# A change to a kernel

A Trainium2 kernel in raw Bass. Each change is traced through the code before it is run; then its result is given, and at the end why.

## The inputs

From the reference program:

~~~python
kernel_name = 'mk_gnn_resnorm_d1_gnn_r32_89f8e5'
_drawn_inputs = setup_inputs
def setup_inputs(seed: int=0):
    np.random.seed(seed)
    _w = jnp.asarray
    def _rec_inputs():
        import jax
        import jax.numpy as jnp
        _gk = jax.random.key(seed)
        x = -0.0002117 + 1 * jax.random.normal(jax.random.fold_in(_gk, 1), (10000, 512), jnp.float32)
        src = jax.random.randint(jax.random.fold_in(_gk, 2), (10000,), 0, 10000, jnp.int32)
        dst = jnp.minimum((10000 * jax.random.uniform(jax.random.fold_in(_gk, 3), (10000,)) ** 2.0).astype(jnp.int32), 9999)
        _o = jnp.argsort(dst, stable=True)
        src = src[_o]
        dst = dst[_o]
        return (x, src, dst)
    x, src, dst = _rec_inputs()
    def _L0_gnn_setup():
        import jax, jax.numpy as jnp
        import numpy as np
        from functools import partial
        N_NODES = 50000
        N_EDGES = 5000
        D = 512
        N_LAYERS = 8
        LN_EPS = 1e-05
        def _layer_norm(x, g, b):
            mu = jnp.mean(x, axis=-1, keepdims=True)
            var = jnp.mean(jnp.square(x - mu), axis=-1, keepdims=True)
            return (x - mu) * jax.lax.rsqrt(var + LN_EPS) * g + b
        key = jax.random.key(seed)
        ks = jax.random.split(key, 4)
        features = jax.random.normal(ks[0], (N_NODES, D), dtype=jnp.float32)
        src = jax.random.randint(ks[1], (N_EDGES,), 0, N_NODES, dtype=jnp.int64)
        dst = jax.random.randint(ks[2], (N_EDGES,), 0, N_NODES, dtype=jnp.int64)
        Ws = jax.random.normal(ks[3], (N_LAYERS, D, D), dtype=jnp.float32) * (1.0 / np.sqrt(D))
        bs = jnp.zeros((N_LAYERS, D), dtype=jnp.float32)
        ln_g = jnp.ones((N_LAYERS, D), dtype=jnp.float32)
        ln_b = jnp.zeros((N_LAYERS, D), dtype=jnp.float32)
        return {'features': features, 'src': src, 'dst': dst, 'Ws': Ws, 'bs': bs, 'ln_g': ln_g, 'ln_b': ln_b}
    _L0_gnn_all = _L0_gnn_setup()
    _L0_gnn_in = {k: v for k, v in _L0_gnn_all.items() if k in ('Ws', 'bs', 'ln_g', 'ln_b')}
    del _L0_gnn_all
    return {'x': x, 'src': src, 'dst': dst, 'L0_gnn_Ws': _L0_gnn_in['Ws'], 'L0_gnn_bs': _L0_gnn_in['bs'], 'L0_gnn_ln_g': _L0_gnn_in['ln_g'], 'L0_gnn_ln_b': _L0_gnn_in['ln_b']}
def setup_inputs(seed=0):
    import zlib
    import numpy as np
    out = dict(_drawn_inputs(seed))
    spreads = {'L0_gnn_bs': (0.0, 0.1), 'L0_gnn_ln_g': (1.0, 0.2), 'L0_gnn_ln_b': (0.0, 0.1)}
    factors = {}
    for name, (base, spread) in spreads.items():
        noise = np.random.default_rng([zlib.crc32(name.encode()), seed]).standard_normal(out[name].shape)
        drawn = base * np.exp(spread * noise) if base else spread * noise
        out[name] = jnp.asarray(drawn.astype(out[name].dtype))
    for name, factor in factors.items():
        out[name] = (out[name] * factor).astype(out[name].dtype)
    return out
~~~

## The kernel

This version passes the check below. Parts that the changes do not touch are left out, as marked.

~~~python
import concourse.bass as bass
from concourse import mybir
from contextlib import ExitStack
N = 10000
E = 10000
D = 512
LAYERS = 8
EPS = 1e-5
P = 128
KB = D // P
ET = P - 1
NE = 80
NR = 80
PADDED = NR * P
GS = 5
SC = 8
RUN = 32
RUNS = 3
CR = RUN * P
UN = 2 * GS
# ... lines 21 to 28 left out
ROWS = PADDED + 1024
NT = NE + UN
TRIO = 3
# ... lines 32 to 44 left out
LC = LAYERS - 1
FAC_STEPS = 8
KINDS = 5
# ... lines 48 to 62 left out
def build(nc, x, src, dst, dst_prev, dst_row, Ws, bs, ln_g, ln_b, out):
    hbufs = [nc.dram_tensor(f"h_rows{i}", (ROWS, D), f32).ap() for i in range(2)]
    rank_d = nc.dram_tensor("node_rows", (P, NR), i32).ap()
    coef_d = nc.dram_tensor("row_factors", (KINDS, LC, SLACK + RUNS * CR), f32).ap()
    vec_d = nc.dram_tensor("row_vectors", (LAYERS, 2 * KINDS, D), f32).ap()
    abc_d = nc.dram_tensor("variance_terms", (LC, 3), f32).ap()
    outs_d = nc.dram_tensor("out_degrees", (PADDED, COLS), f32).ap()
    ctx = ExitStack()
    with ctx:
        def sb(n, s, d=f32):
            return ctx.enter_context(nc.sbuf_tensor(n, s, d))
        def sem(n):
            return ctx.enter_context(nc.semaphore(n))
        agg_t = sb("agg_t", [P, KB, PADDED])
        with nc.sbuf_tensor("dst_low_digits", [P, (NE - HT) // G, P, G], bf16) as kept_digits:
            dst_lo_a = kept_digits
        w_all = sb("w_all", [P, 2, KB, D], f32r)
        w_hi, w_lo = w_all[:, 0, :, :], w_all[:, 1, :, :]
        w_raw = sb("w_raw", [P, 2, D])
        b_rows = sb("b_rows", [P, D], f32r)
        b_raw = w_raw
        with nc.sbuf_tensor("rows", [P, UN, D], f32) as gathered:
# ... lines 85 to 94 stand in the diff
        co_fac_t = sb("constant_factors", [P, TRIO, P], f32r)
        iota = sb("iota", [P, P])
        ones_w = sb("ones_w", [P, P], f32r)
        negm = sb("negm", [2, 1])
        idx = sb("idx", [P, 2, NT + UN], i32)
        idx_now, idx_h = idx[:, 0, :], idx[:, 1, :]
        idx_f = idx[:, 0, 0:NR]
        by_tile = sb("by_tile", [P, 2, NT + AHEAD])
        wgt, rel = by_tile[:, 0, :], by_tile[:, 1, :]
        q0 = sb("q0", [1, NT], i32)
        lay_t = sb("lay_t", [1, LAYERS], i32)
        at_t = sb("at_t", [1, 6], i32)
        slot = sb("slot", [P, UN + 2], i32)
        quads_t = slot[0:1, UN:UN + 2]
        small = sb("small", [P, 25])
        stats = small[:, 0:12].rearrange("p (a b) -> p a b", b=6)
        mv = small[:, 12:16].rearrange("p (a b) -> p a b", b=2)
        var, rstd, mhalf, zcol = small[:, 16:18], small[:, 18:20], small[:, 20:21], small[:, 21:25]
        ps_g = ctx.enter_context(nc.psum_tensor("ps_a", [P, GS, KB, P], f32))
        ps_a = [ps_g[:, i, :, :] for i in range(GS)]
        ps_y = [ctx.enter_context(nc.psum_tensor(f"ps_y{i}", [P, D], f32)) for i in range(2)]
        ps_z = ctx.enter_context(nc.psum_tensor("ps_z", [P, D], f32))
        ps_l = [ps_g[:, 2 * i:2 * i + 2, :, :].rearrange("p a k n -> p (a k n)") for i in range(2)]
# ... lines 118 to 124 stand in the diff
        def view(flat, shape, d):
            if d is not f32:
                flat = flat.bitcast(d)
            if len(shape) == 3:
                flat = flat.rearrange("p (a b) -> p a b", b=shape[2])
            if len(shape) == 4:
                flat = flat.rearrange("p (a b c) -> p a b c", b=shape[2], c=shape[3])
            if len(shape) == 5:
                flat = flat.rearrange("p (a b c d) -> p a b c d", b=shape[2], c=shape[3], d=shape[4])
            return flat
        def words(shape, d):
            size = 1
            for n in shape[1:]:
                size *= n
            return size * (2 if d is bf16 else 4) // 4
        def part(shape, d=f32):
            n = words(shape, d)
            flat = agg_t[:, :, :].rearrange("p k n -> p (k n)")[0:shape[0], Space.at:Space.at + n]
            Space.at += n
            return view(flat, shape, d)
        def lent(home, at, shape, d=f32):
            return view(home[0:shape[0], at:at + words(shape, d)], shape, d)
        w_raw_f = w_raw[:, :, :].rearrange("p a n -> p (a n)")
        rows_f = rows[:, :, :].rearrange("p a n -> p (a n)")
# ... lines 149 to 153 left out
        ramp = lent(w_raw_f, 0, [P, P, G], bf16)
        zero_row = part([P, D])
# ... lines 156 to 165 left out
        ones_r = lent(rows_f, 0, [P, NC * P])
        outs, ins = part([NR, P]), part([NR, P])
        outs_c = lent(rows_f, NC * P, [NR, P, COLS])
        w_ring = [rows[:, 6 + n, :] for n in range(4)]
# ... lines 170 to 173 left out
        only, mixed, plain = part([NR, P]), part([NR, P]), part([NR, P])
# ... lines 175 to 178 left out
        before = part([NR, NC])
# ... lines 180 to 184 left out
        dtab = lent(rows_f, NC * P + P * COLS, [P, NE, COLS])
# ... lines 186 to 199 left out
        p_b, p_g, p_z = [part([LC, D]) for _ in range(3)]
        Space.at = spot
        Space.at = spot - 2 * words([P, 2, CE], bf16)
        v_hi = part([LC, 3, D], f32r)
        Space.at = spot
        v_lo = lent(rows_f, NC * P, [LC, 3, D], f32r)
        c_cols = part([P, KB, LC * 9])
        b_stats, b_mv, b_var, b_rstd = part([LC, 6]), part([LC, 2]), part([LC, 1]), part([LC, 1])
        u_stats, u_mv = part([LC, 3, 6]), part([LC, 3, 2])
        abc = part([LC, 3])
# ... lines 210 to 221 left out
        after, Space.at = Space.at, spot
        src_hi_t = part([NR, NE * P], bf16)
        src_lo_t = part([P, NE * P], bf16)
        spot = Space.at = max(after, Space.at)
        dst_hi_t = part([NR, NE * P], bf16)
        dst_lo_t = part([P, NE * P], bf16)
        after, Space.at = Space.at, spot
        put_hi, put_lo = part([P, 2 * CT // G, NR, G], bf16), part([P, 2 * CT // G, P, G], bf16)
        put_v = part([P, 2 * CT // G, 7, NR, G], bf16)
        assert Space.at <= after
        assert after <= KB * PADDED, after
        Space.at = spot
        sum_p, sum_n = part([P, 2, P, G], bf16), part([P, 2, RUNS * RUN, G], bf16)
        sum_v = part([P, 2, 3, RUNS * RUN, G], bf16)
        assert Space.at <= after
        Space.at = over
        cls, scans = part([NR, NC, P]), part([NR, NC, P])
# ... lines 239 to 245 stand in the diff
        col_sum, col_scan, pos = [part([P, NC, NE]) for _ in range(3)]
        l_v, l_g, l_p = part([LC, 3, D]), part([LC, D]), part([LC, D])
        l_u, l_b = l_v[:, 0, :], l_v[:, 1, :]
        assert Space.at <= over + words([P, NE, NR + P], bf16), (Space.at, over)
        def dst_low(pack):
            return (dst_lo_a, pack) if pack < (NE - HT) // G else (dst_lo_z, pack - (NE - HT) // G)
        GX = 4
        Space.at = (GX - 1) * PADDED + (NR // GX - 1) * D
        f_stats, f_mean = part([P, FS, 6]), part([P, 2 * FS, 2])
        f_var, f_rstd, f_shift = part([P, 2 * FS]), part([P, 2 * FS]), part([P, 2 * FS])
        assert GX == KB and Space.at <= KB * PADDED
        def final_rows(t, n):
            at = t // GX * D
            return agg_t[0:n, t % GX, at:at + D]
        prm_in = sem("parameters_in")
        bst_ok = sem("bias_stats_made")
# ... lines 262 to 277 left out
        ends_ok = sem("edge_ends_made")
        lay_ok = sem("layer_counts_made")
        q0_ok = sem("first_columns_made")
        rank_ok = sem("node_rows_made")
        rank_st = sem("node_rows_stored")
        rank_in = sem("node_rows_in")
        w0_in = sem("first_weights_in")
        ss_hot = sem("sum_one_hots_made")
        ss_sel = sem("sum_weights_made")
        ss_mm = sem("sums_added")
        ss_done = sem("constant_sums_made")
        vari_ok = sem("row_variances_made")
        sqrt_ok = sem("row_roots_made")
        fac_ok = sem("row_factors_made")
        fac_step = sem("row_factor_steps")
        fh_ok = sem("row_factors_high_made")
        fl_ok = sem("row_factors_low_made")
        vh_ok = sem("row_vectors_high_made")
        vl_ok = sem("row_vectors_low_made")
        fac_st = sem("row_factors_stored")
        fill_st = sem("row_factors_filled")
        co_in = sem("constant_factors_in")
        co_pe = sem("constant_products_done")
        co_h = sem("constant_gelu_done")
        co_st = [sem(f"constant_rows_stored{k}") for k in range(TRIO)]
        co_tick = sem("constant_ticks")
        hot_ok = sem("one_hots_made")
        hist_ok = sem("histograms_done")
        turn_ok = sem("one_hots_turned")
        turned = sem("turned_one_hots_kept")
        val_ok = sem("lookup_values_ready")
        lk_ok = sem("lookup_rows_out")
        lk_ev = sem("lookup_rows_copied")
        mk_ok = sem("lookup_rows_masked")
        rd_ok = sem("lookup_rows_summed")
        fl_ev = sem("lookup_sums_kept")
        sc_in = sem("flagged_one_hots_made")
        sc_ok = sem("flagged_chunk_added")
        sums_ok = sem("row_sums_made")
# ... lines 317 to 334 left out
        h_clear = sem("h_cleared")
        prev_in = sem("dst_prev_in")
        tick = sem("pool_ticks")
        g_in = [sem(f"rows_gathered{k}") for k in range(UN)]
# ... lines 339 to 355 left out
        dve_tick = sem("dve_ticks")
# ... lines 357 to 367 left out
        v_tail = sem("tail_cleared")
# ... lines 369 to 383 left out
        def layer_counts(eng, L, earlier=None):
            word = eng.value_load(lay_t[0:1, L:L + 1], min_val=0, max_val=(1 << 21) - 1)
            pairs = within(word & 255, 0, NR // 2 - PAIRS_MIN) + PAIRS_MIN
            its = within((word >> 8) & 255, 0, NE // UN - ITS_MIN) + ITS_MIN
            trios = within(word >> 16, 0, N // (TRIO * P) + 1 - TRIOS_MIN) + TRIOS_MIN if L > 0 else 0
# ... lines 389 to 391 left out
        def place(eng, n, most):
            return eng.value_load(at_t[0:1, n:n + 1], min_val=SLACK if n in (2, 3) else 0, max_val=most)
        def tile_at(first, group, size):
            return within(first + group * size, 0, NT - size)
        def column(eng, t, first_row):
            row = eng.value_load(q0[0:1, bass.ds(t, 1)], min_val=SLACK, max_val=ROWS)
            return within(row - first_row, 0, PADDED - P)
        def trio_row(rb, g):
            return within(rb - (g + 1) * (TRIO * P), 0, SLACK + PADDED - TRIO * P)
        def both(factors):
            return factors.bitcast(f32r).unsqueeze(0).to_broadcast([2, KINDS, TRIO * P])
# ... lines 403 to 412 left out
        def _(sp):
# ... lines 414 to 417 left out
            for tile, table in ((p_b, bs), (p_g, ln_g), (p_z, ln_b)):
                sp.dma_start(tile, table[0:LC, :]).then_inc(prm_in, 16)
# ... lines 420 to 423 left out
            for n in range(2):
                sp.dma_start(coef_d[n * 3:n * 3 + 2, :, 0:SLACK].rearrange("a l (b n) -> (a l) b n", b=2),
                             b_rows[32:32 + 2 * LC, 0:SLACK // 2].bitcast(f32).unsqueeze(1).to_broadcast([2 * LC, 2, SLACK // 2]))\
                  .then_inc(fill_st, 16)
            sp.dma_start(coef_d[2, :, :].rearrange("l (p n) -> p l n", n=P),
                         ones_w[0:(SLACK + RUNS * CR) // P, :].bitcast(f32).unsqueeze(1).to_broadcast([(SLACK + RUNS * CR) // P, LC, P]))\
              .then_inc(fill_st, 16)
            def clear(h):
                sp.dma_start(h.rearrange("(a p) n -> p a n", p=P),
                             zero_row.unsqueeze(1).to_broadcast([P, ROWS // P, D])).then_inc(h_clear, 16)
# ... lines 434 to 439 left out
            for n in range(4, KB * LC):
# ... lines 441 to 444 left out
            sp.wait_ge(u_mm, KB * LC)
# ... lines 446 to 449 left out
            for n in (0, 3):
                kinds = min(3, KINDS - n)
                sp.dma_start(vec_d[1:LAYERS, n:n + kinds, :], v_hi[:, 0:kinds, :].bitcast(f32)).then_inc(vec_st, 16)
            sp.wait_ge(vl_ok, 1)
            for n in (0, 3):
                kinds = min(3, KINDS - n)
                sp.dma_start(vec_d[1:LAYERS, KINDS + n:KINDS + n + kinds, :], v_lo[:, 0:kinds, :].bitcast(f32)).then_inc(vec_st, 16)
            sp.wait_ge(us_ok, 2)
            sp.dma_start(abc_d, abc).then_inc(ab_st, 16)
            sp.wait_ge(ab_st, 16)
            sp.dma_start(abc_b, abc_d.partition_broadcast(P)).then_inc(ab_in, 16)
            sp.wait_ge(lay_ok, 1)
            chunks = place(sp, 5, RUNS)
            sp.sem_inc(fac_st, 16)
            with sp.Fori(0, chunks) as c:
                for n, made_ok, halves in ((0, fh_ok, fac_hi), (3, fl_ok, fac_lo)):
                    sp.wait_ge(made_ok, c * 2 + 2)
                    sp.sem_inc(sp_tick, 1)
                    sp.dma_start(coef_d[n:n + 2, :, bass.ds(c * CR + SLACK, CR)].rearrange("k l (p n) -> p (k l) n", n=RUN),
                                 halves.bitcast(f32).rearrange("p k l n -> p (k l) n")).then_inc(fac_st, 16)
            sp.wait_ge(fac_st, chunks * 32 + 16)
            sp.sem_inc(sp_tick, 1)
            sp.wait_ge(fill_st, 48)
            sp.wait_ge(vec_st, 64)
            sp.wait_ge(h_clear, 32)
            sp.wait_ge(lay_ok, 1)
            sp.wait_ge(q0_ok, 1)
            rb = place(sp, 3, ROWS)
            qb = place(sp, 2, ROWS)
            def weights(L, q):
                sp.wait_ge(w_ok, done(L * KB + q - 1))
                if q == 0:
                    sp.wait_ge(b_ok, done(L))
                sp.dma_start(w_raw[:, q % 2, :], Ws[L, q * P:(q + 1) * P, :]).then_inc(raw_in[q % 2], 16)
            counts = layer_counts(sp, 0)
            for L in range(LAYERS):
                pairs, its, _, pb, ib, _ = counts
                base = pb * 2
                first_row = rb if L > 0 else qb
                if L > 0:
                    for q in range(2, KB):
# ... lines 491 to 493 left out
                sp.wait_ge(agg_ok, done(ib * UN + its * UN))
                sp.sem_inc(sp_tick, 1)
                sp.dma_start(gam, ln_g[L, :].partition_broadcast(P)).then_inc(gb_in, 16)
                sp.dma_start(bet, ln_b[L, :].partition_broadcast(P)).then_inc(gb_in, 16)
                if L + 1 < LAYERS:
                    counts = layer_counts(sp, L + 1, counts)
                if L + 1 < LAYERS:
                    for q in range(2):
                        weights(L + 1, q)
                    with sp.Fori(0, pairs) as pair:
                        c = pair * 2
                        for k in range(2):
# ... lines 506 to 508 left out
                            sp.dma_start(hbufs[L % 2][bass.ds(within(first_row + (c + k) * P, 0, ROWS - P), P), :], made[k])\
# ... lines 510 to 513 left out
            def load(q):
                sp.dma_start(agg_t[:, :, bass.ds(q * D, D)],
                             x[bass.ds(q * D, D), :].rearrange("(k p) n -> p k n", p=P)).then_inc(x_in, 16)
# ... lines 517 to 526 left out
            at = (QUADS - 1) * D
            for k in range(FULL % GX):
                sp.dma_start(agg_t[:, k, at:at + D], x[at + k * P:at + k * P + P, :]).then_inc(x_in, 16)
# ... lines 530 to 535 left out
        def _(pool):
# ... lines 537 to 563 left out
            def link(ins):
                steps[0] += 1
                ins.then_inc(q_step, 1)
                pool.wait_ge(q_step, steps[0])
# ... lines 568 to 570 left out
            link(g.tensor_tensor(b_rstd, b_var, mhalf[0:LC, :], ALU.pow))
# ... lines 572 to 605 left out
            scaled(at_f[:, 4:5], at_f[:, 1:2], (SC - 1) / 2, SC)
# ... lines 607 to 626 left out
            for n, size, extra in ((0, 2 * P, 1), (1, UN * ET, 0), (2, TRIO * P, 0)):
# ... lines 628 to 642 left out
            link(g.tensor_scalar(quad_f[:, 0:1], quad_f[:, 0:1], float(QUADS - 2), None, ALU.min))
            link(g.tensor_copy(quads_t, quad_f))
            g.engine_nop().then_inc(lay_ok, 1)
            pool.wait_ge(w0_in, 16 * KB)
            for n in range(KB):
                pool.wait_ge(wh_ok, n + 1)
                g.tensor_tensor(w_lo[:, n, :], w_ring[n], w_hi[:, n, :].bitcast(f32), ALU.subtract).then_inc(w_ok, 1)
            pool.wait_ge(vh_ok, 1)
            pool.wait_ge(deg_ok, 1)
            g.tensor_tensor(v_lo, l_v, v_hi.bitcast(f32), ALU.subtract).then_inc(vl_ok, 1)
            pool.wait_ge(vec_st, 64)
            pool.wait_ge(w_ok, done(KB))
            def turn(L, table, ib, group, landed=None):
                i = ib * UN + group * UN
                for k in range(UN):
                    if k % GS == 0:
                        pool.wait_ge(ix_ok, ib * 2 + group * 2 + (L * 2 + k // GS + 1))
# ... lines 660 to 667 stand in the diff
                     .then_inc(g_in[k], 16)
            def load_factors(L, n):
                own = coef_d[:, L - 1, bass.ds(trio_row(rb, n), TRIO * P)]
                g.dma_start(co_fac.rearrange("r a n -> r (a n)"), both(own)).then_inc(co_in, 16)
            def sum_stage(L, table, its, ib, pb, constants):
                landed = None
                if L > 0:
                    with pool.Fori(1, constants[0]) as n:
                        pool.wait_ge(co_pe, (constants[1] + n) * TRIO)
                        pool.sem_inc(tick, 1)
                        load_factors(L, n)
                    stored(pb * 2)
                    landed = constants[0] + constants[1]
                with pool.Fori(0, its) as group:
                    turn(L, table, ib, group, landed)
            def low(j, c, k):
                pool.wait_ge(hi_ok, done(j + 1))
                pool.sem_inc(tick, 1)
                g.tensor_tensor(s_lo[:, k, :, :], agg_t[:, :, bass.ds(c * P, P)], s_hi[:, k, :, :].bitcast(f32),
                                ALU.subtract).then_inc(lo_ok, 1)
            def inverse(j, k):
                pool.wait_ge(mv_ok, done(j + 1))
                pool.sem_inc(tick, 1)
# ... lines 691 to 699 left out
                    for k in range(2):
                        low(base + c + k + 2, c + k + 2, k)
                        inverse(base + c + k, k)
                inverse(base + nb - 2, 0)
                inverse(base + nb - 1, 1)
            def stored(n):
                for k in range(2):
                    pool.wait_ge(h_st[k], 16 + n * 8)
                    pool.sem_inc(tick, 1)
            counts, rb = layer_counts(pool, 0), place(pool, 3, ROWS)
            for L in range(LAYERS):
                pairs, its, trios, pb, ib, cb = counts
                sum_stage(L, hbufs[(L - 1) % 2] if L > 0 else x, its, ib, pb, (trios, cb))
                if L + 1 < LAYERS:
                    counts = layer_counts(pool, L + 1, counts)
                if L + 1 < LAYERS:
                    pool.wait_ge(agg_ok, done(ib * UN + its * UN))
                    pool.sem_inc(tick, 1)
                    pool.wait_ge(sel_ok, ib * UN + its * UN + (L + 1) * AHEAD)
                    pool.sem_inc(tick, 1)
                    g.dma_start(co_vec, vec_d[L + 1, :, :].bitcast(f32r)).then_inc(co_in, 16)
                    load_factors(L + 1, 0)
                w_stage(pairs, pb)
            g.engine_nop().then_inc(lo_ok, 2)
            stored(pb * 2 + pairs * 2)
            pool.wait_ge(rank_in, 16)
            def gather(t, n):
                if t >= FS:
                    pool.wait_ge(f_sum, t - FS + 1)
                g.indirect_dma_start(out=rows[0:n, t % FS, :], out_offset=None, in_=hbufs[(LAYERS - 1) % 2][:, :],
                                     in_offset=bass.IndirectOffsetOnAxis(ap=idx_f[0:n, t:t + 1], axis=0))\
                 .then_inc(hf_in[t % FS], 16)
            for t, n in TILES[0:FS]:
                gather(t, n)
            for q, (first, last) in enumerate(GROUPS):
                for t, n in TILES[first + FS:last + FS]:
                    gather(t, n)
                own = places(q)
                pool.wait_ge(f_ve, q + 1)
                g.tensor_tensor(f_rstd[:, own], f_var[:, own], mhalf[:, :].to_broadcast([P, own.stop - own.start]),
                                ALU.pow).then_inc(f_rs, 1)
        @block.vector
        def _(dve):
# ... lines 743 to 746 left out
            def link(ins):
                steps[0] += 1
                ins.then_inc(v_step, 1)
                dve.wait_ge(v_step, steps[0])
# ... lines 751 to 1030 left out
            for c in range(CH):
                k = c % 2
                if c >= 2:
                    dve.wait_ge(put_ok, c - 1)
                own = slice(c * CT, c * CT + CT)
                packs = slice(k * CT // G, (k + 1) * CT // G)
                for hot, n, digits in ((put_lo, 1, P), (put_hi, 0, NR)):
                    form = [P, CT // G, digits, G]
                    v.tensor_tensor(hot[:, packs, :, :], ramp[:, 0:digits, :].unsqueeze(1).to_broadcast(form),
                                    packed(spot_b[:, n, own]).unsqueeze(2).to_broadcast(form), ALU.is_equal)\
                     .then_inc(v_step, 1)
                steps[0] += 2
                dve.wait_ge(v_step, steps[0])
                for h in range(CT // G):
                    form = [P, 7, NR, G]
                    mine = slice(c * CT + h * G, c * CT + h * G + G)
                    v.tensor_tensor(put_v[:, packs.start + h, :, :, :],
# ... lines 1048 to 1053 stand in the diff
            v.tensor_copy(new_b, new_i).then_inc(news_ok, 1)
            link(v.tensor_copy(got_w.rearrange(flat), ps_f[1][:, 0:3 * NE]))
            link(v.tensor_copy(pieces[:, 4:7, :], got_w))
            link(v.tensor_scalar(got_i[:, 1, :], got_i[:, 1, :], 1, None, ALU.logical_shift_right))
            dve.wait_ge(rank_st, 16)
            for index, n in ((idx_now, 0), (idx_h, 2)):
                link(v.scalar_tensor_tensor(index[:, 0:NE], got_i[:, n, :], float(P), got_i[:, n + 1, :],
                                            ALU.mult, ALU.add))
            def select(i, k):
                return v.tensor_scalar(sel[:, k % GS, :], iota[:, :], rel[:, bass.ds(i, 1)], wgt[:, bass.ds(i, 1)],
                                       ALU.is_equal, ALU.mult)
# ... lines 1065 to 1074 stand in the diff
            link(v.tensor_tensor(wgt[:, 0:NE], got_w[:, 0, :], got_w[:, 2, :], ALU.add))
            dve.wait_ge(rel_ok, 1)
            link(v.tensor_copy(rel[:, 0:NE], ps_f[2][:, 0:NE]))
            link(v.tensor_copy(sum_q[:, 0:NE], ps_f[3][:, 0:NE]))
            link(v.tensor_tensor_scan(scan_q, ones[:, 0:NT], sum_q, 0.0, ALU.mult, ALU.add))
            link(v.tensor_tensor(scan_q, scan_q, sum_q, ALU.subtract))
            link(v.tensor_scalar(past_q, iota[:, 0:NT], cut[:, 0:1], float(SLACK), ALU.is_ge, ALU.add))
            link(v.tensor_tensor(q0[:, :], scan_q[0:1, :], past_q[0:1, :], ALU.add))
            v.tensor_copy(at_t[0:1, 2:3], q0[0:1, bass.ds(first_tile, 1)]).then_inc(q0_ok, 1)
            dve.wait_ge(q0_ok, 1)
            qb = place(dve, 2, ROWS)
            link(v.scalar_tensor_tensor(target, past_q[:, 0:NE], float(-SLACK), scan_q[:, 0:NE], ALU.add, ALU.add))
            link(v.tensor_tensor(got_i[:, 0, :], target, rel[:, 0:NE], ALU.add))
            link(v.tensor_scalar(got_i[:, 1, :], got_i[:, 0, :], 5, P - 1, ALU.logical_shift_right, ALU.bitwise_and))
            link(v.tensor_copy(spot_b[:, 0, :], got_i[:, 1, :]))
# ... lines 1090 to 1096 stand in the diff
                    dve.wait_ge(ss_mm, done(group * 2 + (h - 1)))
                    dve.sem_inc(dve_tick, 1)
                    for hot, n, digits in ((sum_p, 0, P), (sum_n, 1, RUNS * RUN)):
                        form = [P, digits, G]
                        v.tensor_tensor(hot[:, h, :, :], ramp[:, 0:digits, :],
                                        spot_b[:, n, own].unsqueeze(1).to_broadcast(form), ALU.is_equal).then_inc(ss_hot, 1)
                    dve.wait_ge(ss_hot, group * 4 + (h * 2 + 2))
                    form = [P, 3, RUNS * RUN, G]
                    v.tensor_tensor(sum_v[:, h, :, :, :], sum_n[:, h, :, :].unsqueeze(1).to_broadcast(form),
                                    pieces[:, 4:7, own].unsqueeze(2).to_broadcast(form), ALU.mult).then_inc(ss_sel, 1)
            dve.wait_ge(ss_done, 1)
            cols = RUNS * RUN
            link(v.tensor_copy(row_s, ps_f[0][:, 0:cols]))
            for n in range(1, 3):
# ... lines 1111 to 1117 stand in the diff
                made_steps = [0]
                def step(ins):
                    made_steps[0] += 1
                    ins.then_inc(fac_step, 1)
                    dve.wait_ge(fac_step, c * FAC_STEPS + made_steps[0])
                each = row_s[:, bass.ds(c * RUN, RUN)].unsqueeze(1).to_broadcast(form)
                dve.wait_ge(fac_st, c * 32 + 16)
                dve.sem_inc(dve_tick, 1)
                step(v.tensor_tensor(vari, each, term(0), ALU.mult))
                step(v.tensor_tensor(vari, vari, term(1), ALU.add))
                step(v.tensor_tensor(vari, vari, each, ALU.mult))
                step(v.tensor_tensor(vari, vari, term(2), ALU.add))
                v.tensor_scalar(vari, vari, EPS, None, ALU.max).then_inc(vari_ok, 1)
                dve.wait_ge(sqrt_ok, c + 1)
                step(v.reciprocal(root, root))
                step(v.tensor_tensor(work, root, root, ALU.mult))
                step(v.tensor_tensor(work, work, vari, ALU.mult))
# ... lines 1135 to 1139 left out
                for n, factor in ((1, root), (0, vari)):
                    dve.wait_ge(fh_ok, c * 2 + (2 - n))
                    dve.sem_inc(dve_tick, 1)
                    v.tensor_tensor(fac_lo[:, n, :, :], factor, fac_hi[:, n, :, :].bitcast(f32), ALU.subtract).then_inc(fl_ok, 1)
                assert made_steps[0] == FAC_STEPS
            def first_tiles(L):
                for half in range(2):
                    if L > 0:
                        indices(L, first_mixed + half * GS, half)
                tile = first_mixed if L > 0 else first_tile
                for k in range(AHEAD - 1):
                    select(tile + k, k).then_inc(sel_ok, 1)
            def zero_tail(at):
                v.tensor_copy(agg_t[:, :, bass.ds(at * P, 2 * P)],
                              zcol[:, :].unsqueeze(2).to_broadcast([P, KB, 2 * P])).then_inc(v_tail, 1)
            def sum_stage(L, its, pb, ib, nb, constants):
                base = pb * 2
                dve.wait_ge(lo_ok, done(base))
                dve.sem_inc(dve_tick, 1)
                zero_tail(nb - 2)
                v.memset(agg_t[:, :, 0:1], 0.0).then_inc(zero_ok, 1)
                if L == 0:
# ... lines 1162 to 1164 left out
                    v.tensor_copy(agg_t[:, :, bass.ds(within(rb - qb, 0, PADDED - 1), 1)], zcol[:, :].unsqueeze(2)).then_inc(zero_ok, 1)
                tile, first_row = (first_mixed, rb) if L > 0 else (first_tile, qb)
                def tiles():
                    with dve.Fori(0, its) as group:
                        t = tile_at(tile, group, UN)
                        i = ib * UN + group * UN
                        for k in range(UN):
# ... lines 1172 to 1174 left out
                            dve.sem_inc(dve_tick, 1)
                            dve.wait_ge(ev_ok, done(i + k + 1))
                            col = agg_t[:, :, bass.ds(r0, 1)]
                            v.tensor_tensor(col, ps_a[k % GS][:, :, 0:1], col, ALU.add).then_inc(edge_ok, 1)
                            if k % GS == GS - 1:
                                indices(L, t + k // GS * GS + UN, k // GS)
                def chunk(q):
                    if q == 0:
                        dve.wait_ge(y_ok, done(base))
                        dve.sem_inc(dve_tick, 1)
                    dve.wait_ge(raw_in[q % 2], (L * 2 + q // 2 - 1) * 16)
                    dve.sem_inc(dve_tick, 1)
# ... lines 1187 to 1190 left out
                def bias():
                    dve.wait_ge(b_in, (L + 1) * 16)
                    dve.sem_inc(dve_tick, 1)
# ... lines 1194 to 1197 left out
                if L > 0:
# ... lines 1199 to 1202 left out
                    dve.wait_ge(co_pe, (cb + trios) * TRIO)
                    dve.sem_inc(dve_tick, 1)
                select(tile + AHEAD - 1, AHEAD - 1).then_inc(sel_ok, 1)
                if L > 0:
                    dve.wait_ge(co_h, done((cb + trios) * TRIO))
                    dve.sem_inc(dve_tick, 1)
                tiles()
                if L + 1 < LAYERS:
                    dve.wait_ge(ix_ok, ib * 2 + its * 2 + (L * 2 + 2))
                    dve.wait_ge(sel_ok, ib * UN + its * UN + (L + 1) * AHEAD)
                    dve.sem_inc(dve_tick, 1)
                    first_tiles(L + 1)
            def centre(j, k):
# ... lines 1216 to 1218 left out
                dve.sem_inc(dve_tick, 1)
# ... lines 1220 to 1222 left out
                dve.sem_inc(dve_tick, 1)
                v.scalar_tensor_tensor(ps_t[k], ps_y[k][:, :], mv[:, k, 0:1], gam,
                                       ALU.subtract, ALU.mult).then_inc(t_ok, 1)
            def scale(j, k):
                dve.wait_ge(t_ok, done(j + 1))
                dve.sem_inc(dve_tick, 1)
                dve.wait_ge(rs_ok, done(j + 1))
                v.scalar_tensor_tensor(ps_t[k], ps_t[k], rstd[:, k:k + 1], bet,
                                       ALU.mult, ALU.add).then_inc(u_ok, 1)
            def w_stage(L, pairs, pb):
                base, nb = pb * 2, pairs * 2
                dve.wait_ge(gb_in, (L + 1) * 32)
                dve.sem_inc(dve_tick, 1)
                centre(base, 0)
                with dve.Fori(0, pairs - 1) as pair:
                    j = base + pair * 2
                    for k in range(2):
                        centre(j + k + 1, 1 - k)
                        scale(j + k, k)
                scale(base + nb - 2, 0)
                centre(base + nb - 1, 1)
# ... lines 1244 to 1252 stand in the diff
                if L + 1 < LAYERS:
                    counts = layer_counts(dve, L + 1, counts)
                w_stage(L, pairs, pb)
            def add(t, n):
                dve.wait_ge(hf_in[t % FS], 16 * (t // FS + 1))
                own = final_rows(t, n)
                v.tensor_tensor(own, own, rows[0:n, t % FS, :], ALU.add).then_inc(f_sum, 1)
            def spread(t, n):
                dve.wait_ge(f_sum, t + 1)
                v.bn_stats(f_stats[0:n, t % FS, :], final_rows(t, n)).then_inc(f_st, 1)
            def mean(t, n):
                dve.wait_ge(f_st, t + 1)
                v.bn_aggr(f_mean[0:n, t % (2 * FS), :], f_stats[0:n, t % FS, :]).then_inc(f_mv, 1)
            def shift(q):
                own = places(q)
                dve.wait_ge(f_rs, q + 1)
# ... lines 1269 to 1285 left out
        def _(act):
# ... lines 1287 to 1289 left out
            for k in range(TRIO):
                act.sem_inc(co_st[k], 16)
# ... lines 1292 to 1306 left out
            def turn(m):
# ... lines 1308 to 1310 left out
                a.activation(table[:, m // 2 * D:m // 2 * D + D], ps_z[0:rows_n, :], ACT.Copy).then_inc(sturned, 1)
# ... lines 1312 to 1315 left out
            a.activation(c_cols.rearrange("p k (l n) -> p k l n", n=9)[:, :, :, 0],
                         ps_z[:, 0:KB * LC].rearrange("p (k l) -> p k l", l=LC), ACT.Copy).then_inc(cz_ok, 1)
            for q in range((LEVELS + 1) * CH, LOOKUPS * CH):
                if q == (LEVELS + 2) * CH:
                    act.wait_ge(u_mm, KB * LC)
                    act.wait_ge(lb_in, 48)
                    a.activation(l_u, ps_z[0:LC, :], ACT.Copy).then_inc(u_ev, 1)
# ... lines 1323 to 1334 left out
            act.wait_ge(lay_ok, 1)
            act.wait_ge(q0_ok, 1)
            chunks = place(act, 5, RUNS)
            with act.Fori(0, chunks) as c:
                act.wait_ge(vari_ok, c + 1)
                act.sem_inc(act_tick, 1)
                act.wait_ge(fac_st, c * 32 + 16)
                act.sem_inc(act_tick, 1)
                a.activation(root, vari, ACT.Sqrt).then_inc(sqrt_ok, 1)
                for n, factor in ((1, root), (0, vari)):
                    act.wait_ge(fac_ok, c * 2 + (2 - n))
                    act.sem_inc(act_tick, 1)
                    a.activation(fac_hi[:, n, :, :], factor, ACT.Copy).then_inc(fh_ok, 1)
# ... lines 1348 to 1351 left out
            first_tile, first_mixed = place(act, 0, NE), place(act, 1, NE)
            qb, rb = place(act, 2, ROWS), place(act, 3, ROWS)
            def constant_trio(L, n, g):
                row = trio_row(rb, g)
                def store(k):
                    hold(co_h, done(n * TRIO + k + 1))
                    act.dma_start(hbufs[L % 2][bass.ds(row + k * P, P), :], co_out[:, k, :]).then_inc(co_st[k], 16)
                for k in range(TRIO):
                    hold(co_pe, n * TRIO + k + 1)
                    hold(co_st[k], n * 16 + 16)
                    a.activation(co_out[:, k, :], ps_co[k], ACT.Gelu).then_inc(co_h, 1)
                    if k > 0:
                        store(k - 1)
                store(TRIO - 1)
# ... lines 1366 to 1368 left out
            def sum_stage(L, its, pb, ib):
# ... lines 1370 to 1372 left out
                tile, first_row = (first_mixed, rb) if L > 0 else (first_tile, qb)
                with act.Fori(0, its) as group:
                    t = tile_at(tile, group, UN)
                    for k in range(UN):
                        i = ib * UN + group * UN
# ... lines 1378 to 1380 left out
                        a.activation(agg_t[:, :, bass.ds(r0 + 1, P - 1)], ps_a[k % GS][:, :, 1:P], ACT.Copy)\
                         .then_inc(ev_ok, 1)
            def high(j, c, k):
                hold(y_ok, done(j - 1))
                a.activation(s_hi[:, k, :, :], agg_t[:, :, bass.ds(c * P, P)], ACT.Copy).then_inc(hi_ok, 1)
# ... lines 1386 to 1392 left out
            def w_stage(L, pairs, its, pb, ib):
# ... lines 1394 to 1396 left out
                hold(ev_ok, done(ib * UN + its * UN))
                hold(edge_ok, done(ib * UN + its * UN))
                for n in range(3):
                    high(base + n, n, n % 2)
                with act.Fori(0, pairs - 2) as pair:
                    c = pair * 2
                    for k in range(2):
                        j = base + c
                        high(j + k + 3, c + k + 3, 1 - k)
                        gelu(j + k, j, k, L + 1 == LAYERS, bass.ds(within(rb + (c + k) * P, 0, ROWS - P), P))
                high(base + nb - 1, nb - 1, 1)
                for n in range(4, 0, -1):
                    gelu(base + nb - n, base + nb - n - n % 2, n % 2, L + 1 == LAYERS,
                         bass.ds(within(rb + (nb - n) * P, 0, ROWS - P), P))
# ... lines 1411 to 1435 left out
        def _(pe):
# ... lines 1437 to 1475 left out
            def look_up(q):
# ... lines 1477 to 1489 left out
                for h in range(2):
                    m = mm(ps_l[q % 2][:, h * D:h * D + D], values,
                           high[:, c * CE + h * D:c * CE + h * D + D], start=True, stop=True)
# ... lines 1493 to 1509 left out
            def turn_constants():
                pe.wait_ge(c_ok, 1)
                pe.wait_ge(sturned, 4 * CH)
                for k in range(KB):
                    m = nc.tensor.transpose(ps_z[:, k * LC:k * LC + LC], p_b[:, k * P:k * P + P],
                                            ident_f[0:LC, 0:LC])
                m.then_inc(ct_ok, 1)
            def multiply(n):
# ... lines 1518 to 1521 left out
                mm(ps_z[0:LC, :], c_cols[:, n % KB, at:at + LC], w_ring[n % 4], start=n == 0,
                   stop=n == KB * LC - 1).then_inc(u_mm, 1)
# ... lines 1524 to 1567 left out
                pe.wait_ge(rank_ok, 1)
                pe.wait_ge(u_ev, 1)
                places(0)
            for lev in range(LEVELS):
                lookup(lev)
            lookup(REAL, turn_constants)
            lookup(LEVELS + 1)
            lookup(LEVELS + 2, first_places)
            lookup(LEVELS + 3)
            for c in range(CH):
                k = c % 2
                for j in range(CT):
                    t, pack = c * CT + j, (k * CT + j) // G
                    if j % G == 0:
                        pe.wait_ge(put_in, t // G + 1)
                    mm(ps_f[0][:, 0:4 * NE].rearrange("p (a b) -> p a b", b=NE), put_lo[:, pack, :, j % G],
                       put_v[:, pack, 0:4, :, j % G], start=t == 0, stop=t == NE - 1)
# ... lines 1585 to 1595 stand in the diff
            mm(sums, ident_b, nothing, start=True, stop=False)
            with pe.Fori(0, groups) as group:
                for h in range(2):
                    pe.wait_ge(ss_sel, group * 2 + (h + 1))
                    pe.sem_inc(pe_tick, 1)
                    for j in range(G):
                        m = mm(sums.rearrange("p (a b) -> p a b", a=3), sum_p[:, h, :, j], sum_v[:, h, :, :, j],
                               start=False, stop=False)
                    m.then_inc(ss_mm, 1)
            mm(sums, ident_b, nothing, start=False, stop=True).then_inc(ss_done, 1)
            def constant_stage(L, pb, trios, cb):
                pe.wait_ge(t_ok, done(pb * 2))
                pe.sem_inc(pe_tick, 1)
                with pe.Fori(0, trios) as g:
                    pe.wait_ge(co_in, (cb + g) * 16 + (L + 1) * 16)
                    pe.sem_inc(pe_tick, 1)
                    for k in range(TRIO):
                        pe.wait_ge(co_h, done((cb + g) * TRIO - TRIO + k + 1))
                        pe.sem_inc(pe_tick, 1)
                        mm(ps_co[k], co_fac[:, k, :], co_vec, start=True, stop=True).then_inc(co_pe, 1)
            def sum_stage(L, its, ib):
                with pe.Fori(0, its) as group:
                    for k in range(UN):
                        i = ib * UN + group * UN
# ... lines 1620 to 1623 left out
                        for b in range(KB):
                            m = mm(ps_a[k % GS][:, b, :], rows[:, k, b * P:(b + 1) * P], sel[:, k % GS, :],
                                   start=True, stop=True)
                        m.then_inc(agg_ok, 1)
            def bridge(L, pb):
# ... lines 1629 to 1632 left out
                for _ in range(BRIDGE):
# ... lines 1634 to 1667 left out
def kernel(x, src, dst, L0_gnn_Ws, L0_gnn_bs, L0_gnn_ln_g, L0_gnn_ln_b):
# ... lines 1669 to 1685 left out
    args.append(nc.dram_tensor("out_0", (N, D), f32, kind="ExternalOutput").ap())
    build(nc, *args)
    return run(nc, [arrays], core_ids=[0]).results[0]["out_0"]
~~~

## The check

Each version is built for the chip and then run in the instruction-level simulator with its race detector on. The run must end, and the outputs must be finite and agree with the reference within bounds. A version can fail by a data race, a semaphore race, a deadlock, NaN or inf, wrong values, a read of memory that it has not written, or a refusal by the build. The simulator fills memory that was never written with NaN and refuses most reads of bytes that still belong to an earlier tile.

## Change 1, to the kernel above

~~~diff
--- before.py
+++ after.py
@@ -85,10 +85,11 @@
             rows = gathered
         s_hi = sb("s_hi", [P, 2, KB, P], f32r)
         s_lo = sb("s_lo", [P, 2, KB, P], f32r)
-        sb("rows_rest", [P, UN - 5, D])
+        sb("rows_made", [P, 2, D])
         co_vec_t = sb("constant_vectors", [P, D], f32r)
+        sb("rows_rest", [P, UN - 7, D])
         made = [rows[:, 4, :], rows[:, 5, :]]
-        gam, bet = rows[:, 6, :], rows[:, 7, :]
+        gam, bet = rows[:, 8, :], rows[:, 9, :]
         with nc.sbuf_tensor("sel", [P, GS, P], f32) as selections:
             sel = selections
         sb("sel_first", [P, GS - TRIO, P])
@@ -118,7 +119,7 @@
         ps_f = [ps_g[:, i, :, :].rearrange("p k n -> p (k n)") for i in range(GS)]
         ps_r = [ps_f[4][:, 0:CT], ps_y[0][:, 0:CT]]
         ps_co = [ps_y[0][:, :], ps_y[1][:, :], ps_f[3]]
-        co_out, co_vec, co_fac = rows[:, 6:9, :], co_vec_t[0:2 * KINDS, :], co_fac_t[0:2 * KINDS, :, :]
+        co_out, co_vec, co_fac = rows[:, 7:10, :], co_vec_t[0:2 * KINDS, :], co_fac_t[0:2 * KINDS, :, :]
         ps_t = [ps_z[:, :], ps_f[4]]
         class Space:
             at = 0
@@ -239,7 +240,7 @@
         spot, Space.at = Space.at, over
         row_s, abc_b = part([P, RUNS * RUN]), part([P, LC, 3])
         vari, root, work = [part([P, LC, RUN]) for _ in range(3)]
-        fac_hi, fac_lo = [part([P, 2, LC, RUN], f32r) for _ in range(2)]
+        fac_hi, fac_lo = [lent(w_raw_f, n * 2 * LC * RUN, [P, 2, LC, RUN], f32r) for n in range(2)]
         assert Space.at <= spot
         Space.at = spot
         keep = part([P, NC, NE], bf16)
@@ -660,8 +661,11 @@
                         pool.sem_inc(tick, 1)
                         pool.wait_ge(agg_ok, done(i + k - GS))
                         pool.sem_inc(tick, 1)
-                    if 6 <= k < 6 + TRIO and L > 0:
-                        pool.wait_ge(co_st[k - 6], landed * 16 + 16)
+                    if k == 6 and L > 0:
+                        pool.wait_ge(co_pe, landed * TRIO)
+                        pool.sem_inc(tick, 1)
+                    if k > 6 and L > 0:
+                        pool.wait_ge(co_st[k - 7], landed * 16 + 16)
                         pool.sem_inc(tick, 1)
                     g.indirect_dma_start(out=rows[:, k, :], out_offset=None, in_=table[:, :],
                                          in_offset=bass.IndirectOffsetOnAxis(ap=slot[:, k:k + 1], axis=0))\
@@ -1048,6 +1052,9 @@
                                     put_hi[:, packs.start + h, :, :].unsqueeze(1).to_broadcast(form),
                                     pieces[:, :, mine].unsqueeze(2).to_broadcast(form), ALU.mult)\
                      .then_inc(put_in, 1)
+            dve.wait_ge(lay_ok, 1)
+            first_tile, first_mixed, rb = place(dve, 0, NE), place(dve, 1, NE), place(dve, 3, ROWS)
+            groups, chunks = place(dve, 4, NE // SC), place(dve, 5, RUNS)
             dve.wait_ge(put_ok, CH)
             link(v.tensor_copy(got_i.rearrange(flat), ps_f[0][:, 0:4 * NE]))
             link(v.tensor_scalar(new_i, got_i[:, 1, :], 1, None, ALU.bitwise_and))
@@ -1065,10 +1072,6 @@
             def indices(L, t, half):
                 table = idx_h if L > 0 else idx_now
                 v.tensor_copy(slot[:, half * GS:half * GS + GS], table[:, bass.ds(t, GS)]).then_inc(ix_ok, 1)
-            dve.wait_ge(lay_ok, 1)
-            first_tile = place(dve, 0, NE)
-            first_mixed = place(dve, 1, NE)
-            rb = place(dve, 3, ROWS)
             for half in range(2):
                 indices(0, first_tile + half * GS, half)
             link(v.tensor_tensor(got_w[:, 0, :], got_w[:, 0, :], got_w[:, 1, :], ALU.add))
@@ -1090,7 +1093,6 @@
             link(v.tensor_scalar(got_i[:, 2, :], got_i[:, 0, :], 12, 5, ALU.logical_shift_right, ALU.logical_shift_left))
             link(v.tensor_scalar(got_i[:, 0, :], got_i[:, 0, :], RUN - 1, None, ALU.bitwise_and))
             link(v.tensor_tensor(spot_b[:, 1, :], got_i[:, 0, :], got_i[:, 2, :], ALU.add))
-            groups = place(dve, 4, NE // SC)
             with dve.Fori(0, groups) as group:
                 for h in range(2):
                     own = bass.ds(group * SC + h * G, G)
@@ -1111,7 +1113,6 @@
                 link(v.tensor_tensor(row_s, row_s, ps_f[0][:, n * cols:n * cols + cols], ALU.add))
             dve.wait_ge(ab_in, 16)
             form = [P, LC, RUN]
-            chunks = place(dve, 5, RUNS)
             def term(n):
                 return abc_b[:, :, n:n + 1].to_broadcast(form)
             with dve.Fori(0, chunks) as c:
@@ -1244,9 +1245,6 @@
                 scale(base + nb - 1, 1)
             first_tiles(0)
             counts = layer_counts(dve, 0)
-            dve.wait_ge(fac_st, chunks * 32 + 16)
-            dve.sem_inc(dve_tick, 1)
-            link(v.memset(agg_t[:, :, 1:4 * P], 0.0))
             for L in range(LAYERS):
                 pairs, its, trios, pb, ib, cb = counts
                 sum_stage(L, its, pb, ib, pairs * 2, (trios, cb))
@@ -1585,11 +1583,11 @@
                     m = mm(ps_f[1][:, 0:3 * NE].rearrange("p (a b) -> p a b", b=NE), put_lo[:, pack, :, j % G],
                            put_v[:, pack, 4:7, :, j % G], start=t == 0, stop=t == NE - 1)
                 m.then_inc(put_ok, 1)
+            pe.wait_ge(lay_ok, 1)
+            groups = place(pe, 4, NE // SC)
             pe.wait_ge(news_ok, 1)
             mm(ps_f[2][:, 0:NE], upto_b, new_b, start=True, stop=True)
             mm(ps_f[3][:, 0:NE], ones_b, new_b, start=True, stop=True).then_inc(rel_ok, 1)
-            pe.wait_ge(lay_ok, 1)
-            groups = place(pe, 4, NE // SC)
             sums = ps_f[0][:, 0:3 * RUNS * RUN]
             nothing = zero_row.bitcast(bf16)[:, 0:3 * RUNS * RUN]
             pe.wait_ge(ss_sel, 1)
~~~

### Trace

1. Hunks in order.
- Rows area: `rows_made` (2), `co_vec_t` (1) and `rows_rest` (3) replace `rows_rest` (5) and `co_vec_t` (1). `gam`, `bet` move to rows 8, 9.
- `co_out` moves from rows 6..8 to rows 7..9.
- `fac_hi`, `fac_lo` leave `agg_t` for `w_raw_f`.
- Pool `turn`: k == 6 waits `co_pe`; k = 7, 8, 9 wait `co_st[k - 7]`.
- Vector: five of the `place` reads move ahead of `put_ok`, and the old reads go.
- Vector: the `fac_st` wait, its tick and the linked memset of `agg_t[:, :, 1:4 * P]` go.
- Tensor: the `lay_ok` wait and `place(pe, 4, ...)` move ahead of `news_ok`.

2. Address arithmetic. One row is D = 512 words, 2048 bytes. `s_hi` is 2*4*128 = 1024 words, rows 0 and 1; `s_lo` is rows 2 and 3. `rows_made` is then rows 4 and 5, matching `made`. `co_vec_t` is row 6 and `rows_rest` rows 7 to 9. The total is 2+1+3 = 6, as before 5+1, so later addresses stand. Earlier `co_vec_t` was row 9.

3. Can a gather into row 6 destroy `co_vec` while the Tensor engine reads it? The wait is `co_pe, landed * TRIO`, with landed = trios + cb. Each `constant_stage` matmul increments `co_pe` once, so with cb = 0 and trios = T the last one gives 3T; the wait equals it. In later layers cb carries the sum. Row 6 is therefore written only after the last product. Is the wait satisfiable? `sum_stage` on Pool finishes all `load_factors` for n = 1..T-1 before the gathers, and n = 0 was loaded a layer earlier. `constant_stage` needs `co_in`, `t_ok` and `co_h`, none of which needs a row 6 gather of this layer. No cycle appears.

4. Reload of `co_vec` in row 6: Pool waits `agg_ok, done(ib * UN + its * UN)` before `g.dma_start(co_vec, ...)`. All Tensor reads of row 6 precede that. The initial `w_ring[0]` also sits in row 6; `w_lo` reads it under `w_ok`, and `pool.wait_ge(w_ok, done(KB))` precedes the gathers.

5. `co_out` rows 7, 8, 9 against gathers: k = 7 waits `co_st[0]`, k = 8 `co_st[1]`, k = 9 `co_st[2]`, each at landed*16+16. The extra 16 is the initial `act.sem_inc(co_st[k], 16)`. UN = 10, so k stops at 9 and the index at 2. Mapping and counts agree.

6. `gam` in row 8 now meets `co_out[1]`, and `bet` in row 9 meets `co_out[2]`. Can the next layer's Gelu overwrite them while Vector reads? For `gam`, the product waits `t_ok, done(pb * 2)`, after every `centre`; Gelu waits `co_pe`. For `bet`, the last reader is `scale`, which posts `u_ok`. The `gelu` body is left out, though it consumes what `scale` makes and precedes the constants in Scalar's program. In the other direction, `gam` and `bet` are loaded after `agg_ok` of the layer, hence after gathers 8 and 9, hence after the stores. Sound. Final gathers come after `stored(pb * 2 + pairs * 2)`, past the last `scale`.

7. `fac_hi` and `fac_lo`: 2*7*32 = 448 words each, at 0 and 448, ending at 896 of `w_raw`'s 1024. `lent` bitcasts to f32r and views four dimensions; Scalar writes `fac_hi`, Vector writes `fac_lo`, both in SBUF with legal operands.

8. Who else owns `w_raw` then? `ramp` holds its first words (G = 4 from SC = 8 gives 256) and is read while `sum_p`, `sum_n` are made. Vector waits `ss_hot` in each half and later `ss_done`; Scalar writes `fac_hi` only after `vari_ok` and `fac_ok`, raised later by Vector. Closed. Between chunks, Scalar and Vector both wait `fac_st, c * 32 + 16`: 16, 48, 80 for c = 0, 1, 2. Both stores of the preceding chunk have landed.

9. Next owner: `weights(1, 0)` is issued by Sync after its own `sp.wait_ge(fac_st, chunks * 32 + 16)`, so it cannot overtake the stores. `b_raw` is the same memory, and Vector awaits `b_in` at 16 for the bias of layer 0. The line issuing that load is left out. If it sits on Sync in the layer loop it follows the `fac_st` wait; from another queue it would need its own. The printed lines do not decide this; it is the residual risk.

10. The removed `fac_st` wait. In `agg_t` it guarded `fac_hi` and `fac_lo` as DMA sources, and they are no longer there. `row_s`, `vari`, `root` and `work` remain. Scalar's last reads are the `fac_hi` copies; Vector waits `fh_ok, c * 2 + 2` before its last subtract. Vector's own reads precede `zero_tail` in its strict FIFO, a write after a read rather than the stale read-after-write that the Trainium skill's VectorE page warns of. Did `fac_st` cover `h_clear` or `vec_st`? Sync waits those two, in the printed lines, after `fac_st`; they likely need no replacement on Vector. `abc_b`, filled by DMA, was awaited through `ab_in`.

11. The removed memset: can an unwritten column be read in layer 0? The first tile has r0 = 0; column 0 is zeroed, and Scalar writes r0+1..r0+127. A later tile's r0 is the count of new nodes before it, at most the preceding r0 plus 127, hence already written. At the cut `past_q` adds one, so r0 may reach r0+128; exactly that column is zeroed by `bass.ds(within(rb - qb, 0, PADDED - 1), 1)`. The last 256 columns come from `zero_tail(nb - 2)`. Only if PAIRS_MIN padded a tiny graph would a middle block stay unwritten; 10000 edges with squared-uniform destinations leave thousands of rows. Whether `bridge` reads these columns is left out.

12. `link` counts at trace time, so dropping one linked instruction shortens `v_step` increments and waits together.

13. Moved reads on Vector. `at_t` entries 0, 1, 3 were already read after `lay_ok` alone. Entry 4 was read by Tensor and entry 5 by Sync under `lay_ok` only, so Pool writes both. Entry 2 stays after `q0_ok`. Could Pool's `lay_ok` need something Vector makes after the new wait, such as `news_ok`? Every `put_in` is issued before it, and Tensor can finish `put_ok`. Pool's inputs before `lay_ok` are partly left out; the visible ones are counts in `at_f` and `quad_f`, not looked-up values.

14. Tensor: waiting `lay_ok` before `news_ok` delays `rel_ok`. Vector waits `rel_ok` later, and its `lay_ok` wait is already past, so no mutual wait shows. `groups` is still defined before its loop.

15. Weighing. Slot 6 carries the riskiest new access, and `pool.wait_ge(co_pe, landed * TRIO)` closes it. The `w_raw` reuse is closed for weights by Sync's `fac_st` wait, with the unseen layer 0 bias load as remaining doubt: a data race would come first if anything does. After that come an unseen reader of the zeroed columns and a late `lay_ok`. The forecast is a pass.

Verdict before the run: it passes the check (chance of passing: 82 in 100).

### Result

The version failed with a data race.

~~~text
RaceCondition: Single-core race (core 0)
WRITE(agg_t) without proper synchronization with prior op READ(agg_t) which is DVE instruction #482, but this WRITE is only synchronized with DVE instructions through #481.
Prior Instruction I-5439 : DVE TensorTensor out=[dt.float32r@w_raw_set+672:[[1024, 128], [1, 224]]] in=[dt.float32@agg_t_set+11445:[[40960, 128], [1, 224]], dt.float32@w_raw_set+224:[[1024, 128], [1, 224]]] op=AluOpType.subtract  update:S[row_factors_low_made]++1
Current Instruction I-5494 : DVE TensorCopy out=[dt.float32@agg_t_set:R[DVE_tmp_5501][[40960, 128], [10240, 4], [1, 256]]] in=[dt.float32@small_set+21:[[25, 128], [1, 4], [0, 256]]]  update:S[tail_cleared]++1
~~~

## Trying a fix

The message pairs a prior read, DVE #482, with the `zero_tail` copy of layer 0 (`update:S[tail_cleared]`); the write is synchronized only through #481. The prior is the `fac_lo` subtract with n == 1: it outputs at `w_raw` word 448 + 224 = 672 and reads `root` in `agg_t`. Its increment goes to `fl_ok`, and Vector never waits on that. The deleted `fac_st` wait supplied the order, since Sync stores `fac_lo` only after `fl_ok`. Step 10 of the trace relied on Vector's queue order instead. The last chunk's n == 0 subtract, which reads `vari`, is equally open. A repair must order both before the first layer's write. Each chunk posts two increments, so `chunks * 2` on `fl_ok`, placed before the layer loop, covers both without restoring the store wait or the memset.

~~~diff
--- before.py
+++ after.py
@@ -1246,4 +1246,6 @@
             first_tiles(0)
             counts = layer_counts(dve, 0)
+            dve.wait_ge(fl_ok, chunks * 2)
+            dve.sem_inc(dve_tick, 1)
             for L in range(LAYERS):
                 pairs, its, trios, pb, ib, cb = counts
~~~

Both subtracts of every chunk are counted by `chunks * 2`, and Vector issues them before this wait, so it can be met. Scalar's reads are already covered by `fh_ok`. Nothing increments `fl_ok` later in the printed lines, and the tick follows the pattern of the removed wait. Remaining risks are a hidden reader of columns that the deleted memset wrote, and the unprinted layer 0 bias load into `w_raw`. Both look smaller than the closed fault. Chance of passing: 85 in 100.

The patched version failed with a data race.

~~~text
RaceCondition: Single-core race (core 0)
READ(row_factors) without proper synchronization with prior op WRITE(row_factors) that updates row_factors_stored to 32, but this READ only waited on row_factors_stored >= 16. Both are SDMA packets (numbered per (queue, engine) ring, over the whole run, in the order their producers registered them): prior is packets on HWDGE queue of SP (qSPDynamicHW) engines 0,1,2,3,4,5,6,7,8,9,10,11,12,13,14,15 (#54 on engine 0); current is packets on SWDGE queue 0 (qPoolDynamic) engines 0,1 (#111 on engine 0): different DMA queues, and nothing but a waited semaphore orders packets across queues. Remedy: wai [cut]
[cut]
~~~

### A second try, on top of the first

The `zero_tail` race is gone, and a second one that it hid now shows; the message is cut in its remedy. The read is Pool's DMA on `qPoolDynamic` from `row_factors`, that is `load_factors(L + 1, 0)` on `coef_d` in layer 0. The prior is Sync's store, which takes `fac_st` to 32, while the reader is covered only to 16, the value from the chunk loop's wait at c = 0. The deleted Vector wait for `chunks * 32 + 16` had reached Pool through `sel_ok`. `fl_ok` proves the halves made, not stored in DRAM. Pool must therefore wait for the full `fac_st` count before its first load. Placed there, the wait leaves Vector's layer 0 free of the stores, as the change intended; later loads follow it in Pool's program.

~~~diff
--- before.py
+++ after.py
@@ -723,4 +723,7 @@
                     pool.sem_inc(tick, 1)
                     g.dma_start(co_vec, vec_d[L + 1, :, :].bitcast(f32r)).then_inc(co_in, 16)
+                    if L == 0:
+                        pool.wait_ge(fac_st, place(pool, 5, RUNS) * 32 + 16)
+                        pool.sem_inc(tick, 1)
                     load_factors(L + 1, 0)
                 w_stage(pairs, pb)
~~~

Sync starts `fac_st` at 16 and adds 32 per chunk, so the wait is the final count and covers every store; Vector and Scalar finish the chunks without Pool's help, so it is reachable. Pool reads `at_t` entry 5 just as it already reads entry 3. Remaining risks are one more Pool register, some other DMA that relied on the deleted wait, and a column that the deleted memset used to fill. Chance of passing: 80 in 100.

The patched version passed the check.

The run confirms that the `fl_ok` wait and the Pool wait on `fac_st` suffice together; the patched version was not run on a chip. The second wait was never tested alone. The patch cures both faults for the check; the memset stays deleted and the factors stay moved, as the change wanted. Vector now waits for its last subtracts before layer 0, and Pool waits for all the stores before its first factor load. The wait on `fl_ok` serves the check's demand for observed completion; the wait on `fac_st` orders the load after the stores themselves. The second try says that Vector's layer 0 is left free of the stores. In the printed lines that can hold only up to its `w_stage`, which waits `gb_in`, from loads that Sync issues after its own `fac_st` wait. Restoring Vector's `fac_st` wait before the layer loop was the other place (not run).

## Why change 1 failed

The check's rule decides: a Vector compute instruction's write must be synchronized with the completion of an earlier Vector compute instruction's read of the same bytes, even though both are on the same engine. Before the change, one wait on a DMA's semaphore gave Vector that completion indirectly.

For this pair the chip is likely unharmed. The skill pages give VectorE a strict FIFO, and another subtract and the selects of `first_tiles(0)` lie between. Not run.

On different queues, as here, only a waited semaphore orders one DMA's read after another DMA's write, and being on one queue does not order them either.

On a chip. Only the checker objects to the Vector pair; by the code and the pages no harm to the result on a chip follows from it (not run).

The trace in hindsight. Step 10 went wrong. It closed with "Vector's own reads precede `zero_tail` in its strict FIFO", which takes issue order for completion order. The page cited warns about read-after-write and gives no licence from the checker. Listing who waits on `fl_ok` would have shown that, in the printed lines, only Sync does.

The same step asked what else `fac_st` carried but looked only at Sync's own waits and at `abc_b`. It never followed `coef_d` to Pool, where `load_factors` had been ordered through Vector and `sel_ok`. Its view that `h_clear` needed no replacement fits the last run: the patched version adds no wait on it and passed.

Step 15 placed the likeliest race in `w_raw`, while the reported ones are in `agg_t` and `row_factors`.

To carry over. When a wait on a DMA's semaphore is removed, list everything it ordered indirectly, among it the engine's own last reads that fed the DMA, and other engines' reads of what the DMA stored. Do not close a same-engine overwrite by queue order where the checker asks for observed completion.
